# A change to a kernel

A Trainium2 kernel in raw Bass. Each change is traced through the code before it is run; then its result is given, and at the end why.

## The inputs

From the reference program:

~~~python
kernel_name = 'mk_adj_preln_d2_adj_512_28f7ba'
~~~

The reference program's inputs, by name, type and shape:

~~~text
x: float32 [128, 128, 512]
adj: float32 [128, 128]
L0_gnn_b: float32 [128]
L1_gnn_Wq: float32 [512, 512]
L1_gnn_bq: float32 [512]
L1_gnn_Wk: float32 [512, 512]
L1_gnn_bk: float32 [512]
L1_gnn_Wv: float32 [512, 512]
L1_gnn_bv: float32 [512]
~~~

## The kernel

This version passes the check below.

~~~python
from contextlib import ExitStack
import numpy as np
import concourse.bass as bass
from concourse import mybir
ALU = mybir.AluOpType
ACT = mybir.ActivationFunctionType
F32 = mybir.dt.float32
F16 = mybir.dt.float16
U32 = mybir.dt.uint32
AX = mybir.AxisListType
P = 128
H, HD = 8, 64
GROUP = 4
RING = 8
H_SCALE = 2.0 ** 11
W_SCALE = 2.0 ** 14
P_SCALE = 2.0 ** -21
BIAS_SHARE = 2.0 ** -8
EXP_BITS = 0x7F800000
LOAD_AHEAD, MOMENTS_AHEAD, NORM_AHEAD, TURN_AHEAD, PREP_AHEAD, X1_AHEAD = 8, 6, 5, 5, 4, 1
ATTN_BEHIND, OUT_BEHIND, STORE_BEHIND = 5, 6, 7
def graph_layers(nc, x, adj, b0, wq, bq, wk, bk, wv, bv, out):
    B, N, D = x.shape
    assert N == P and D == H * HD and B % (2 * GROUP) == 0
    KC = D // P
    VW = HD + 1
    VP = HD + 2
    with ExitStack() as ctx:
        def sb(name, shape, dt=F32):
            return ctx.enter_context(nc.sbuf_tensor(name, shape, dt))
        def ps(name, shape, dt=F32):
            return ctx.enter_context(nc.psum_tensor(name, shape, dt))
        def sem(name):
            return ctx.enter_context(nc.semaphore(name))
        ident = sb("ident", [P, P])
        ones = sb("ones", [P, P])
        adj_sb = sb("adj_sb", [P, P])
        mask8 = sb("mask8", [P, P])
        adjT = sb("adjT", [P, 2, P], F16)
        w_raw = sb("w_raw", [P, 3, KC, D])
        w16 = sb("w16", [P, 3, 2, KC, D], F16)
        bqk = sb("bqk", [P, 2, KC])
        b0_col = sb("b0_col", [P, 1])
        bv_rows = sb("bv_rows", [P, D])
        peak = sb("peak", [P, 4])
        peak_all = sb("peak_all", [P, 4])
        peak_min = sb("peak_min", [P, 4])
        pow2 = sb("pow2", [P, 4])
        pow2_inv = sb("pow2_inv", [P, 4])
        pow2_inv15 = sb("pow2_inv15", [P, 4])
        pow2_invx = sb("pow2_invx", [P, 4])
        up = sb("up", [P, 4])
        down = sb("down", [P, 4])
        undo = sb("undo", [P, 3])
        redo = sb("redo", [P, 2])
        score_scale = sb("score_scale", [P, 1])
        bqk_peak = sb("bqk_peak", [P, 2])
        w_peak = sb("w_peak", [P, 2])
        bqk_up = sb("bqk_up", [P, 2, KC])
        minus_half = sb("minus_half", [P, 1])
        eps = sb("eps", [P, 1])
        plus_minus = sb("plus_minus", [P, 2])
        x_in = sb("x_in", [P, RING, D])
        xbv = sb("xbv", [P, D])
        x1 = sb("x1", [P, RING, D])
        y = sb("y", [P, 2, D])
        stats = sb("stats", [P, 2, 6])
        mean_var = sb("mean_var", [P, 2, 2])
        var_eps = sb("var_eps", [P, 2, 1])
        inv_std = sb("inv_std", [P, 2, 1])
        h_mul = sb("h_mul", [P, 2, 2])
        h_add = sb("h_add", [P, 2, 1])
        h32 = sb("h32", [P, 2, D])
        h16 = sb("h16", [P, 4, 2, D], F16)
        hT = sb("hT", [P, 2, 2, KC, GROUP, P], F16)
        a_max = sb("a_max", [P, RING, 1])
        c_col = sb("c_col", [P, RING, 1])
        qk32 = sb("qk32", [P, 2, GROUP * P])
        qkT = sb("qkT", [P, 2, 2, 2, KC, GROUP, P], F16)
        v16 = sb("v16", [P, 2, 2, GROUP, H, VP], F16)
        masked = sb("masked", [P, H, P])
        row_max = sb("row_max", [P, H])
        shifted = sb("shifted", [P, H, P])
        probs = sb("probs", [P, H, P])
        probs16 = sb("probs16", [P, 2, H, P], F16)
        probsT = sb("probsT", [P, 2, H, P], F16)
        inv_sum = sb("inv_sum", [P, 2, H // 2])
        out_scale = sb("out_scale", [P, 2, H // 2])
        attn = sb("attn", [P, 2, D])
        proj = ps("proj", [P, 4, 512])
        A_BANK, V_BANK = 2, 3
        sc = ps("sc", [P, 2, 512])
        o_ps = ps("o_ps", [P, 2, 512])
        o_view = o_ps[:, :, 0:H // 2 * VW].rearrange("p t (h e) -> p t h e", e=VW)
        x_loaded = [sem(f"x_loaded{i}") for i in range(RING)]
        y_stored = [sem(f"y_stored{i}") for i in range(2)]
        adj_loaded, bias_loaded = sem("adj_loaded"), sem("bias_loaded")
        w_loaded = [sem(f"w_loaded{j}") for j in range(3)]
        ident_step, pool_const = sem("ident_step"), sem("pool_const")
        peak_done, peak_all_done, scale_step, scale_done = sem("peak_done"), sem("peak_all_done"), sem("scale_step"), sem("scale_done")
        w_peak_done, down_done, undo_done, redo_done, bias_done, score_scale_done = (
            sem("w_peak_done"), sem("down_done"), sem("undo_done"), sem("redo_done"), sem("bias_done"), sem("score_scale_done"))
        mask_done, adjT_ready, heads_done, rests_done = sem("mask_done"), sem("adjT_ready"), sem("heads_done"), sem("rests_done")
        bn_done, mv_done, norm_step, norm_done = sem("bn_done"), sem("mv_done"), sem("norm_step"), sem("norm_done")
        h32_done, h_head_done, h_rest_done = sem("h32_done"), sem("h_head_done"), sem("h_rest_done")
        hT_done = [sem(f"hT_done{i}") for i in range(GROUP)]
        a_ready, a_evac = sem("a_ready"), sem("a_evac")
        qk_ready, qk_evac, qk_head_done, qk_rest_done = sem("qk_ready"), sem("qk_evac"), sem("qk_head_done"), sem("qk_rest_done")
        v_ready, v_head_done, v_evac = sem("v_ready"), sem("v_head_done"), sem("v_evac")
        s_ready, masked_done, max_done, shifted_done, probs_done = (
            sem("s_ready"), sem("masked_done"), sem("max_done"), sem("shifted_done"), sem("probs_done"))
        probs_head_done, probs_rest_done, probsT_done = sem("probs_head_done"), sem("probs_rest_done"), sem("probsT_done")
        o_ready, inv_sum_done, out_scale_done, o_evac = sem("o_ready"), sem("inv_sum_done"), sem("out_scale_done"), sem("o_evac")
        c_done, xc_done, x1_done, y_done = sem("c_done"), sem("xc_done"), sem("x1_done"), sem("y_done")
        def wait(eng, s, count):
            if not isinstance(count, int) or count > 0:
                eng.wait_ge(s, count)
        def in_range(base, k):
            return not isinstance(base, int) or 0 <= base + k < B
        def qk_place(k, u, part):
            return qkT[:, k // GROUP % 2, part, u // KC, u % KC, :, :].rearrange("p g n -> p (g n)")
        MATRICES = (3, 0, 2, 1)
        TAIL = [(B, k) for k in range(-ATTN_BEHIND, 0)]
        pairs_of_banks = (sc, proj[:, 0:2, :])
        def wait_transposed(eng, base, k):
            eng.wait_ge(hT_done[k % GROUP], 4 * (base + k - k % GROUP) + 16)
        def slots(eng, slot, after_first=None):
            for k in range(RING):
                slot(0, k)
                if k == 0 and after_first:
                    after_first()
            with eng.Fori(RING, B - 2 * RING + 1, RING) as base:
                for k in range(RING):
                    slot(base, k)
            for k in range(RING):
                slot(B - RING, k)
        block = ctx.enter_context(nc.Block())
        @block.sync
        def _(sp):
            def load(base, k):
                if in_range(base, k):
                    wait(sp, x1_done, base + k - RING + 1)
                    sp.dma_start(x_in[:, k % RING, :], x[base + k, :, :]).then_inc(x_loaded[k % RING], 16)
            def store(base, k):
                if in_range(base, k):
                    sp.wait_ge(y_done, base + k + 1)
                    sp.dma_start(out[base + k, :, :], y[:, k % 2, :]).then_inc(y_stored[k % 2], 16)
            load(0, 0)
            sp.dma_start(adj_sb[:, :], adj).then_inc(adj_loaded, 16)
            for k in range(1, PREP_AHEAD):
                load(0, k)
            for j, w in ((0, wq), (2, wv), (1, wk)):
                sp.dma_start(w_raw[:, j, :, :], w.rearrange("(c p) n -> p c n", p=P)).then_inc(w_loaded[j], 16)
            for k in range(PREP_AHEAD, LOAD_AHEAD):
                load(0, k)
            def transpose(base, k):
                if in_range(base, k):
                    sp.dma_start_transpose(
                        hT[:, k // GROUP % 2, :, :, k % GROUP, :].rearrange("p s c n -> p (s c) n"),
                        h16[:, k % 4, :, :].rearrange("p s n -> p (s n)")).then_inc(hT_done[k % GROUP], 16)
            def transpose_probs(base, k):
                if in_range(base, k):
                    sp.dma_start_transpose(probsT[:, :, :, :].rearrange("p s h n -> p (s h) n"),
                                           probs16[:, :, :, :].rearrange("p s h n -> p (s h n)")).then_inc(probsT_done, 16)
            def slot(base, k):
                if isinstance(base, int):
                    load(base, k + LOAD_AHEAD)
                else:
                    sp.wait_ge(o_evac, base + k - OUT_BEHIND + 1)
                    sp.dma_start(x_in[:, k % RING, :], x[base + k + LOAD_AHEAD, :, :]).then_inc(x_loaded[k % RING], 16)
                if isinstance(base, int) and in_range(base, k - ATTN_BEHIND):
                    sp.wait_ge(probs_rest_done, base + k - ATTN_BEHIND + 1)
                    wait(sp, o_ready, base + k - ATTN_BEHIND)
                transpose_probs(base, k - ATTN_BEHIND)
                if isinstance(base, int) and in_range(base, k + TURN_AHEAD):
                    m = base + k + TURN_AHEAD
                    sp.wait_ge(h_rest_done, m + 1)
                    wait(sp, qk_ready, 2 * (m - m % GROUP - GROUP))
                    wait(sp, v_ready, m + 1 - 2 * GROUP)
                transpose(base, k + TURN_AHEAD)
                store(base, k - STORE_BEHIND)
            for k in range(TURN_AHEAD):
                sp.wait_ge(h_rest_done, k + 1)
                transpose(0, k)
            slots(sp, slot)
            for k in range(-ATTN_BEHIND, 0):
                sp.wait_ge(probs_rest_done, B + k + 1)
                sp.wait_ge(o_ready, B + k)
                transpose_probs(B, k)
                store(B, k - 2)
            store(B, -2)
            store(B, -1)
            for k in range(2):
                sp.wait_ge(y_stored[k], 16 * (B // 2))
        @block.gpsimd
        def _(pool):
            pool.memset(ident[:, :], 0.0).then_inc(ident_step, 1)
            pool.memset(minus_half[:, :], -0.5).then_inc(pool_const, 1)
            pool.memset(eps[:, :], 1e-5).then_inc(pool_const, 1)
            pool.memset(plus_minus[:, 0:1], H_SCALE).then_inc(pool_const, 1)
            pool.memset(plus_minus[:, 1:2], -H_SCALE).then_inc(pool_const, 1)
            pool.wait_ge(ident_step, 1)
            pool.affine_select(out=ident[:, :], in_=ident[:, :], compare_op=ALU.not_equal, fill=1.0, base=0,
                               pattern=[[-1, P]], channel_multiplier=1).then_inc(ident_step, 1)
            pool.wait_ge(pool_const, 4)
            def norm_scales(base, k):
                if in_range(base, k):
                    r = k % 2
                    m = base + k
                    pool.wait_ge(mv_done, m + 1)
                    pool.tensor_tensor(var_eps[:, r, :], mean_var[:, r, 1:2], eps[:, :], ALU.add).then_inc(norm_step, 1)
                    pool.wait_ge(norm_step, 3 * m + 1)
                    pool.tensor_tensor(inv_std[:, r, :], var_eps[:, r, :], minus_half[:, :],
                                       ALU.pow).then_inc(norm_step, 1)
                    pool.wait_ge(norm_step, 3 * m + 2)
                    wait(pool, h_head_done, m - 1)
                    wait(pool, h32_done, m - 1)
                    pool.tensor_tensor(h_mul[:, r, :], inv_std[:, r, :].to_broadcast([P, 2]), plus_minus[:, :],
                                       ALU.mult).then_inc(norm_step, 1)
                    pool.wait_ge(norm_step, 3 * m + 3)
                    pool.tensor_tensor(h_add[:, r, :], mean_var[:, r, 0:1], h_mul[:, r, 1:2],
                                       ALU.mult).then_inc(norm_done, 1)
            def rest(base, k):
                if in_range(base, k):
                    pool.wait_ge(h32_done, base + k + 1)
                    pool.wait_ge(h_head_done, base + k + 1)
                    if in_range(base, k - 4):
                        pool.wait_ge(a_ready, base + k - 3)
                        wait_transposed(pool, base, k - 4)
                    pool.tensor_tensor(h16[:, k % 4, 1, :], h32[:, k % 2, :], h16[:, k % 4, 0, :],
                                       ALU.subtract).then_inc(h_rest_done, 1)
            def finish(base, k):
                if in_range(base, k):
                    m = base + k
                    pool.wait_ge(o_evac, m + 1)
                    pool.wait_ge(x1_done, m + 1)
                    wait(pool, y_stored[k % 2], (m - k % 2) * 8)
                    pool.tensor_tensor(y[:, k % 2, :], attn[:, k % 2, :], x1[:, k % RING, :],
                                       ALU.add).then_inc(y_done, 1)
            def add_c(base, k):
                if in_range(base, k):
                    m = base + k
                    wait(pool, y_done, m - RING + 1)
                    wait(pool, x1_done, m)
                    pool.tensor_tensor(xbv[:, :], x_in[:, k % RING, :], bv_rows[:, :], ALU.add).then_inc(xc_done, 1)
                    pool.wait_ge(xc_done, m + 1)
                    pool.wait_ge(c_done, m + 1)
                    pool.tensor_tensor(x1[:, k % RING, :], xbv[:, :],
                                       c_col[:, k % RING, :].to_broadcast([P, D]), ALU.add).then_inc(x1_done, 1)
            def qk_rest(base, k, u):
                if in_range(base, k):
                    count = 2 * (base + k) + u % 2 + 1
                    pool.wait_ge(qk_evac, count)
                    pool.wait_ge(qk_head_done, count)
                    pool.tensor_tensor(qk_place(k, u, 1), qk32[:, u % 2, :], qk_place(k, u, 0),
                                       ALU.subtract).then_inc(qk_rest_done, 1)
            def peak_over_rows(i):
                c = MATRICES[i]
                pool.wait_ge(peak_done, i + 1)
                pool.partition_all_reduce(peak_all[:, c:c + 1], peak[:, c:c + 1], P,
                                          bass.bass_isa.ReduceOp.max).then_inc(peak_all_done, 1)
            norm_scales(0, 0)
            peak_over_rows(0)
            norm_scales(0, 1)
            rest(0, 0)
            norm_scales(0, 2)
            rest(0, 1)
            norm_scales(0, 3)
            rest(0, 2)
            peak_over_rows(1)
            rest(0, 3)
            peak_over_rows(2)
            norm_scales(0, 4)
            rest(0, 4)
            norm_scales(0, 5)
            peak_over_rows(3)
            pool.wait_ge(bias_loaded, 64)
            for k in range(X1_AHEAD):
                add_c(0, k)
            assert (NORM_AHEAD, MOMENTS_AHEAD) == (5, 6)
            def slot(base, k):
                u = 2 * (k % GROUP)
                add_c(base, k + X1_AHEAD)
                rest(base, k + NORM_AHEAD)
                qk_rest(base, k, u)
                norm_scales(base, k + MOMENTS_AHEAD)
                qk_rest(base, k, u + 1)
                finish(base, k - OUT_BEHIND)
            slots(pool, slot)
            for k in range(-OUT_BEHIND, 0):
                finish(B, k)
        @block.scalar
        def _(act):
            def normalise(base, k):
                if in_range(base, k):
                    m = base + k
                    act.wait_ge(norm_done, m + 1)
                    wait(act, h_rest_done, m - 1)
                    if in_range(base, k - 4):
                        act.wait_ge(a_ready, m - 3)
                        wait_transposed(act, base, k - 4)
                    args = dict(scale=h_mul[:, k % 2, 0:1], bias=h_add[:, k % 2, :])
                    nc.scalar.activation(h32[:, k % 2, :], x_in[:, k % RING, :], ACT.Relu, **args).then_inc(h32_done, 1)
                    nc.scalar.activation(h16[:, k % 4, 0, :], x_in[:, k % RING, :], ACT.Relu, **args).then_inc(h_head_done, 1)
            def qk_out(base, k, u):
                if in_range(base, k):
                    count = 2 * (base + k) + u % 2 + 1
                    if isinstance(base, int) and base == 0 and k % GROUP % 2 == 0 and k < GROUP:
                        act.wait_ge(bias_done, u // KC + 1)
                    act.wait_ge(qk_ready, count)
                    place = proj[:, u % 2, :]
                    bias = bqk_up[:, u // KC, u % KC:u % KC + 1]
                    nc.scalar.activation(qk_place(k, u, 0), place, ACT.Identity, scale=P_SCALE, bias=bias).then_inc(qk_head_done, 1)
                    wait(act, qk_rest_done, count - 2)
                    nc.scalar.activation(qk32[:, u % 2, :], place, ACT.Identity, scale=P_SCALE, bias=bias).then_inc(qk_evac, 1)
            def v_head(base, k):
                if in_range(base, k):
                    act.wait_ge(v_ready, base + k + 1)
                    nc.scalar.activation(v16[:, 0, k // GROUP % 2, k % GROUP, :, 0:HD],
                                         proj[:, V_BANK, :].rearrange("p (h d) -> p h d", d=HD),
                                         ACT.Copy, scale=P_SCALE).then_inc(v_head_done, 1)
            def exps(base, k):
                if in_range(base, k):
                    m = base + k
                    act.wait_ge(shifted_done, m + 1)
                    wait(act, probsT_done, m * 16)
                    nc.scalar.activation(probs16[:, 0, :, :], shifted[:, :, :], ACT.Exp, scale=HD ** -0.5).then_inc(probs_head_done, 1)
                    wait(act, probs_rest_done, m)
                    nc.scalar.activation(probs[:, :, :], shifted[:, :, :], ACT.Exp, scale=HD ** -0.5).then_inc(probs_done, 1)
            def c_of(base, k):
                if in_range(base, k):
                    m = base + k
                    if isinstance(base, int) and m == 0:
                        act.wait_ge(down_done, 1)
                    act.wait_ge(a_evac, m + 1)
                    wait(act, x1_done, m - RING + 1)
                    nc.scalar.activation(c_col[:, k % RING, :], a_max[:, k % RING, :], ACT.Relu, scale=down[:, 3:4],
                                         bias=b0_col[:, :]).then_inc(c_done, 1)
            def w_head(j, batch):
                act.wait_ge(scale_done, batch + 1)
                nc.scalar.activation(w16[:, j, 0, :, :], w_raw[:, j, :, :], ACT.Identity, scale=up[:, j:j + 1]).then_inc(heads_done, 1)
            act.dma_start(b0_col[:, :], b0.rearrange("(p a) -> p a", a=1)).then_inc(bias_loaded, 16)
            act.dma_start(bqk[:, 0, :], bq.rearrange("(c p) -> p c", p=P), allow_slow_non_contiguous=True).then_inc(bias_loaded, 16)
            act.dma_start(bqk[:, 1, :], bk.rearrange("(c p) -> p c", p=P), allow_slow_non_contiguous=True).then_inc(bias_loaded, 16)
            act.dma_start(bv_rows[:, :], bv.partition_broadcast(P)).then_inc(bias_loaded, 16)
            normalise(0, 0)
            act.wait_ge(scale_done, 1)
            act.wait_ge(adjT_ready, 1)
            nc.scalar.activation(adjT[:, 0, :], proj[:, A_BANK, 0:P], ACT.Identity, scale=up[:, 3:4]).then_inc(heads_done, 1)
            for k in range(1, PREP_AHEAD):
                normalise(0, k)
            w_head(0, 1)
            normalise(0, 4)
            w_head(2, 2)
            act.wait_ge(bias_loaded, 64)
            for k in range(X1_AHEAD):
                c_of(0, k)
            def slot(base, k):
                u = 2 * (k % GROUP)
                v_head(base, k - 1)
                c_of(base, k + X1_AHEAD)
                normalise(base, k + NORM_AHEAD)
                qk_out(base, k, u)
                exps(base, k - ATTN_BEHIND)
                qk_out(base, k, u + 1)
            slots(act, slot, after_first=lambda: w_head(1, 3))
            v_head(B, -1)
            for graph in TAIL:
                exps(*graph)
        @block.vector
        def _(dve):
            def stats_of(base, k):
                if in_range(base, k):
                    m = base + k
                    dve.wait_ge(x_loaded[k % RING], 16 * 1 + (m - k % RING) * 2)
                    nc.vector.bn_stats(stats[:, k % 2, :], x_in[:, k % RING, :]).then_inc(bn_done, 1)
            def moments_wait(base, k):
                if in_range(base, k):
                    dve.wait_ge(bn_done, base + k + 1)
                    wait(dve, norm_done, base + k - 1)
            def moments_of(base, k):
                if in_range(base, k):
                    nc.vector.bn_aggr(mean_var[:, k % 2, :], stats[:, k % 2, :]).then_inc(mv_done, 1)
            def adjacency_out(base, k):
                if in_range(base, k):
                    m = base + k
                    dve.wait_ge(a_ready, m + 1)
                    wait(dve, c_done, m - RING + 1)
                    nc.vector.tensor_reduce(a_max[:, k % RING, :], proj[:, A_BANK, :], AX.X, ALU.max).then_inc(a_evac, 1)
            def v_rest(base, k):
                if in_range(base, k):
                    dve.wait_ge(v_head_done, base + k + 1)
                    nc.vector.scalar_tensor_tensor(
                        v16[:, 1, k // GROUP % 2, k % GROUP, :, 0:HD],
                        proj[:, V_BANK, :].rearrange("p (h d) -> p h d", d=HD), P_SCALE,
                        v16[:, 0, k // GROUP % 2, k % GROUP, :, 0:HD], ALU.mult, ALU.subtract).then_inc(v_evac, 1)
            def probs_rest(base, k):
                if in_range(base, k):
                    dve.wait_ge(probs_head_done, base + k + 1)
                    dve.wait_ge(probs_done, base + k + 1)
                    nc.vector.tensor_tensor(probs16[:, 1, :, :], probs[:, :, :], probs16[:, 0, :, :],
                                            ALU.subtract).then_inc(probs_rest_done, 1)
            def softmax_shift(base, k, banks=sc):
                if in_range(base, k):
                    m = base + k
                    wait(dve, shifted_done, m)
                    dve.wait_ge(s_ready, m + 1)
                    nc.vector.scalar_tensor_tensor(masked[:, :, :], banks[:, :, :].rearrange("p t (h n) -> p (t h) n", n=P),
                                                   score_scale[:, :], mask8[:, :].unsqueeze(1).to_broadcast([P, H, P]),
                                                   ALU.mult, ALU.add).then_inc(masked_done, 1)
                    dve.wait_ge(masked_done, m + 1)
                    nc.vector.tensor_reduce(row_max[:, :], masked[:, :, :], AX.X, ALU.max).then_inc(max_done, 1)
                    dve.wait_ge(max_done, m + 1)
                    wait(dve, probs_done, m)
                    nc.vector.tensor_tensor(shifted[:, :, :], masked[:, :, :],
                                            row_max[:, :].unsqueeze(2).to_broadcast([P, H, P]), ALU.subtract).then_inc(shifted_done, 1)
            def attention_out(base, k):
                if in_range(base, k):
                    m = base + k
                    if in_range(base, k + OUT_BEHIND + NORM_AHEAD):
                        dve.wait_ge(h_rest_done, m + OUT_BEHIND + NORM_AHEAD + 1)
                    dve.wait_ge(o_ready, m + 1)
                    nc.vector.reciprocal(inv_sum[:, :, :], o_view[:, :, :, HD]).then_inc(inv_sum_done, 1)
                    dve.wait_ge(inv_sum_done, m + 1)
                    nc.vector.tensor_scalar(out_scale[:, :, :], inv_sum[:, :, :], undo[:, 2:3], None,
                                            ALU.mult).then_inc(out_scale_done, 1)
                    dve.wait_ge(out_scale_done, m + 1)
                    wait(dve, y_done, m - 1)
                    nc.vector.tensor_tensor(attn[:, k % 2, :].rearrange("p (t h d) -> p t h d", t=2, d=HD),
                                            o_view[:, :, :, 0:HD],
                                            out_scale[:, :, :].unsqueeze(3).to_broadcast([P, 2, H // 2, HD]),
                                            ALU.mult).then_inc(o_evac, 1)
            def moments(k):
                stats_of(0, k)
                moments_wait(0, k)
                moments_of(0, k)
            def w_peak_of(j, i):
                dve.wait_ge(w_loaded[j], 16)
                flat = w_raw[:, j, :, :].rearrange("p c n -> p (c n)")
                if j == 2:
                    nc.vector.tensor_reduce(peak[:, 2:3], flat, AX.X, ALU.max, apply_absolute_value=True).then_inc(peak_done, 1)
                    return
                nc.vector.tensor_reduce(w_peak[:, j:j + 1], flat, AX.X, ALU.max, apply_absolute_value=True).then_inc(w_peak_done, 1)
                dve.wait_ge(w_peak_done, 2 + j)
                nc.vector.scalar_tensor_tensor(peak[:, j:j + 1], bqk_peak[:, j:j + 1], BIAS_SHARE, w_peak[:, j:j + 1],
                                               ALU.mult, ALU.max).then_inc(peak_done, 1)
            def scales_of(i):
                c = slice(MATRICES[i], MATRICES[i] + 1)
                dve.wait_ge(peak_all_done, i + 1)
                nc.vector.tensor_scalar(peak_min[:, c], peak_all[:, c], 2.0 ** -40, None, ALU.max).then_inc(scale_step, 1)
                dve.wait_ge(scale_step, 5 * i + 1)
                nc.vector.tensor_scalar(pow2[:, c].bitcast(U32), peak_min[:, c].bitcast(U32), EXP_BITS, None,
                                        ALU.bitwise_and).then_inc(scale_step, 1)
                dve.wait_ge(scale_step, 5 * i + 2)
                nc.vector.reciprocal(pow2_inv[:, c], pow2[:, c]).then_inc(scale_step, 1)
                dve.wait_ge(scale_step, 5 * i + 3)
                nc.vector.tensor_scalar(pow2_inv15[:, c], pow2_inv[:, c], 1.5, None, ALU.mult).then_inc(scale_step, 1)
                dve.wait_ge(scale_step, 5 * i + 4)
                nc.vector.tensor_scalar(pow2_invx[:, c].bitcast(U32), pow2_inv15[:, c].bitcast(U32), EXP_BITS, None,
                                        ALU.bitwise_and).then_inc(scale_step, 1)
                dve.wait_ge(scale_step, 5 * i + 5)
                nc.vector.tensor_scalar(down[:, c], pow2[:, c], 1.0 / (W_SCALE * H_SCALE), None, ALU.mult).then_inc(down_done, 1)
                nc.vector.tensor_scalar(up[:, c], pow2_invx[:, c], W_SCALE, None, ALU.mult).then_inc(scale_done, 1)
            def projection_scales(j, i):
                dve.wait_ge(down_done, i + 1)
                nc.vector.tensor_scalar(undo[:, j:j + 1], down[:, j:j + 1], 1.0 / P_SCALE, None, ALU.mult).then_inc(undo_done, 1)
                if j < 2:
                    dve.wait_ge(scale_done, i + 1)
                    nc.vector.tensor_scalar(redo[:, j:j + 1], up[:, j:j + 1], H_SCALE * P_SCALE, None, ALU.mult).then_inc(redo_done, 1)
                    dve.wait_ge(redo_done, j + 1)
                    nc.vector.tensor_scalar(bqk_up[:, j, :], bqk[:, j, :], redo[:, j:j + 1], None, ALU.mult).then_inc(bias_done, 1)
            def w_rest(j, i):
                dve.wait_ge(heads_done, i + 1)
                nc.vector.scalar_tensor_tensor(w16[:, j, 1, :, :].rearrange("p c n -> p (c n)"),
                                               w_raw[:, j, :, :].rearrange("p c n -> p (c n)"), up[:, j:j + 1],
                                               w16[:, j, 0, :, :].rearrange("p c n -> p (c n)"),
                                               ALU.mult, ALU.subtract).then_inc(rests_done, 1)
            moments(0)
            dve.wait_ge(adj_loaded, 16)
            nc.vector.tensor_reduce(peak[:, 3:4], adj_sb[:, :], AX.X, ALU.max, apply_absolute_value=True).then_inc(peak_done, 1)
            moments(1)
            scales_of(0)
            moments(2)
            dve.wait_ge(scale_done, 1)
            dve.wait_ge(heads_done, 1)
            nc.vector.scalar_tensor_tensor(adjT[:, 1, :], proj[:, A_BANK, 0:P], up[:, 3:4], adjT[:, 0, :],
                                           ALU.mult, ALU.subtract).then_inc(rests_done, 1)
            nc.vector.tensor_scalar(mask8[:, :], adj_sb[:, :], 0.0, -8e9, ALU.is_equal, ALU.mult).then_inc(mask_done, 1)
            nc.vector.memset(v16[:, 0, :, :, :, HD:VW].rearrange("p a g h e -> p (a g h) e"), 1.0).then_inc(mask_done, 1)
            moments(3)
            dve.wait_ge(bias_loaded, 64)
            nc.vector.tensor_reduce(bqk_peak[:, :], bqk[:, :, :], AX.X, ALU.max, apply_absolute_value=True).then_inc(w_peak_done, 1)
            adjacency_out(0, 0)
            w_peak_of(0, 1)
            adjacency_out(0, 1)
            scales_of(1)
            adjacency_out(0, 2)
            w_peak_of(2, 2)
            w_rest(0, 1)
            projection_scales(0, 1)
            adjacency_out(0, 3)
            moments(4)
            scales_of(2)
            w_peak_of(1, 3)
            w_rest(2, 2)
            projection_scales(2, 2)
            moments(5)
            scales_of(3)
            projection_scales(1, 3)
            dve.wait_ge(mask_done, 2)
            dve.wait_ge(undo_done, 3)
            def k_rest():
                w_rest(1, 3)
                nc.vector.tensor_tensor(score_scale[:, :], undo[:, 0:1], undo[:, 1:2], ALU.mult).then_inc(score_scale_done, 1)
                dve.wait_ge(score_scale_done, 1)
            def slot(base, k):
                softmax_shift(base, k - ATTN_BEHIND)
                v_rest(base, k - 1)
                stats_of(base, k + MOMENTS_AHEAD)
                moments_wait(base, k + MOMENTS_AHEAD)
                adjacency_out(base, k + PREP_AHEAD)
                moments_of(base, k + MOMENTS_AHEAD)
                probs_rest(base, k - ATTN_BEHIND)
                attention_out(base, k - OUT_BEHIND)
            slots(dve, slot, after_first=k_rest)
            v_rest(B, -1)
            softmax_shift(*TAIL[0], pairs_of_banks[0])
            for i, (base, k) in enumerate(TAIL):
                if i + 1 < len(TAIL):
                    softmax_shift(*TAIL[i + 1], pairs_of_banks[(i + 1) % 2])
                probs_rest(base, k)
                attention_out(base, k - 1)
            attention_out(*TAIL[-1])
        @block.tensor
        def _(pe):
            PAIRS = ((0, 0), (0, 1), (1, 0))
            def adjacency(base, k):
                if in_range(base, k):
                    pe.wait_ge(h_rest_done, base + k + 1)
                    wait(pe, a_evac, base + k)
                    for i, (s, t) in enumerate(PAIRS):
                        last = nc.tensor.matmul(proj[:, A_BANK, :], adjT[:, s, :], h16[:, k % 4, t, :],
                                                start=(i == 0), stop=(i == 2))
                    last.then_inc(a_ready, 1)
            def qk_chunk(base, k, u):
                if in_range(base, k):
                    if u == 0:
                        for i in range(GROUP):
                            wait_transposed(pe, base, k + i)
                    if isinstance(base, int) and base == 0 and k < GROUP:
                        pe.wait_ge(rests_done, 2 if u < KC else 4)
                    wait(pe, qk_evac, 2 * (base + k) - 1 + u % 2)
                    j, col = u // KC, u % KC
                    for c in range(KC):
                        for i, (s, t) in enumerate(PAIRS):
                            last = nc.tensor.matmul(proj[:, u % 2, :], w16[:, j, s, c, col * P:(col + 1) * P],
                                                    hT[:, k // GROUP % 2, t, c, :, :].rearrange("p g n -> p (g n)"),
                                                    start=(c == 0 and i == 0), stop=(c == KC - 1 and i == 2))
                    last.then_inc(qk_ready, 1)
            def v_rows(base, k):
                if in_range(base, k):
                    if isinstance(base, int) and base + k == 0:
                        pe.wait_ge(rests_done, 3)
                    wait(pe, v_evac, base + k)
                    for c in range(KC):
                        for i, (s, t) in enumerate(PAIRS):
                            last = nc.tensor.matmul(proj[:, V_BANK, :], hT[:, k // GROUP % 2, s, c, k % GROUP, :],
                                                    w16[:, 2, t, c, :], start=(c == 0 and i == 0),
                                                    stop=(c == KC - 1 and i == 2))
                    last.then_inc(v_ready, 1)
            def scores(base, k, banks=sc):
                if in_range(base, k):
                    m = base + k
                    pe.wait_ge(qk_rest_done, 2 * (m - k % GROUP + GROUP))
                    if banks is sc:
                        wait(pe, masked_done, m)
                    for c in range(KC):
                        for i, (s, t) in enumerate(PAIRS):
                            for half in range(2):
                                rows = slice(half * HD, half * HD + HD)
                                last = nc.tensor.matmul(banks[:, half, c * P:(c + 1) * P],
                                                        qkT[rows, k // GROUP % 2, s, 0, c, k % GROUP, :],
                                                        qkT[rows, k // GROUP % 2, t, 1, c, k % GROUP, :],
                                                        start=(i == 0), stop=(i == 2))
                    last.then_inc(s_ready, 1)
            def probs_times_v(base, k):
                if in_range(base, k):
                    m = base + k
                    pe.wait_ge(probsT_done, (m + 1) * 16)
                    pe.wait_ge(v_evac, m + 1)
                    wait(pe, o_evac, m)
                    for h in range(H):
                        for i, (s, t) in enumerate(PAIRS):
                            w = HD if t else VW
                            last = nc.tensor.matmul(o_view[:, h // 4, h % 4, 0:w], probsT[:, s, h % 2 * 4 + h // 2, :],
                                                    v16[:, t, k // GROUP % 2, k % GROUP, h, 0:w],
                                                    start=(i == 0), stop=(i == 2))
                    last.then_inc(o_ready, 1)
            pe.wait_ge(ident_step, 2)
            pe.wait_ge(adj_loaded, 16)
            nc.tensor.transpose(proj[:, A_BANK, 0:P], adj_sb[:, :], ident[:, :]).then_inc(adjT_ready, 1)
            pe.wait_ge(rests_done, 1)
            for k in range(PREP_AHEAD):
                adjacency(0, k)
            def slot(base, k):
                u = 2 * (k % GROUP)
                scores(base, k - ATTN_BEHIND)
                qk_chunk(base, k, u)
                qk_chunk(base, k, u + 1)
                probs_times_v(base, k - OUT_BEHIND)
                adjacency(base, k + PREP_AHEAD)
                v_rows(base, k)
            slots(pe, slot)
            scores(*TAIL[0])
            pe.wait_ge(qk_evac, 2 * B)
            scores(*TAIL[1], pairs_of_banks[1])
            probs_times_v(B, -OUT_BEHIND)
            for i, (base, k) in enumerate(TAIL):
                if i + 2 < len(TAIL):
                    pe.wait_ge(masked_done, base + k + 1)
                    scores(*TAIL[i + 2], pairs_of_banks[i % 2])
                probs_times_v(base, k)
_INS = ["x", "adj", "L0_gnn_b", "L1_gnn_Wq", "L1_gnn_bq", "L1_gnn_Wk", "L1_gnn_bk", "L1_gnn_Wv", "L1_gnn_bv"]
def kernel(**inputs):
    import concourse.bacc as _bacc
    from concourse.bass_utils import run_bass_kernel_spmd as _run
    nc = _bacc.Bacc("TRN2", target_bir_lowering=False, num_devices=1)
    arrays, args = {}, []
    for name in _INS:
        a = np.ascontiguousarray(inputs[name])
        arrays[f"in_{name}"] = a
        args.append(nc.dram_tensor(f"in_{name}", a.shape, mybir.dt.from_np(a.dtype), kind="ExternalInput").ap())
    out = nc.dram_tensor("out_x", inputs["x"].shape, F32, kind="ExternalOutput").ap()
    graph_layers(nc, *args, out)
    r = _run(nc, [arrays], core_ids=[0])
    return r.results[0]["out_x"]
~~~

## The check

Each version is built for the chip and then run in the instruction-level simulator with its race detector on. The run must end, and the outputs must be finite and agree with the reference within bounds. A version can fail by a data race, a semaphore race, a deadlock, NaN or inf, wrong values, a read of memory that it has not written, or a refusal by the build. The simulator fills memory that was never written with NaN and refuses most reads of bytes that still belong to an earlier tile.

## Change 1, to the kernel above

~~~diff
--- before.py
+++ after.py
@@ -82,8 +82,8 @@
         row_max = sb("row_max", [P, H])
         shifted = sb("shifted", [P, H, P])
         probs = sb("probs", [P, H, P])
-        probs16 = sb("probs16", [P, 2, H, P], F16)
-        probsT = sb("probsT", [P, 2, H, P], F16)
+        probs16 = sb("probs16", [P, 2, 2, H, P], F16)
+        probsT = sb("probsT", [P, 2, 2, H, P], F16)
         inv_sum = sb("inv_sum", [P, 2, H // 2])
         out_scale = sb("out_scale", [P, 2, H // 2])
         attn = sb("attn", [P, 2, D])
@@ -155,37 +155,29 @@
                 load(0, k)
             def transpose(base, k):
                 if in_range(base, k):
+                    m = base + k
+                    sp.wait_ge(h_rest_done, m + 1)
+                    wait(sp, qk_ready, 2 * (m - m % GROUP - GROUP))
+                    wait(sp, v_ready, m + 1 - 2 * GROUP)
                     sp.dma_start_transpose(
                         hT[:, k // GROUP % 2, :, :, k % GROUP, :].rearrange("p s c n -> p (s c) n"),
                         h16[:, k % 4, :, :].rearrange("p s n -> p (s n)")).then_inc(hT_done[k % GROUP], 16)
             def transpose_probs(base, k):
                 if in_range(base, k):
-                    sp.dma_start_transpose(probsT[:, :, :, :].rearrange("p s h n -> p (s h) n"),
-                                           probs16[:, :, :, :].rearrange("p s h n -> p (s h n)")).then_inc(probsT_done, 16)
+                    sp.wait_ge(probs_rest_done, base + k + 1)
+                    wait(sp, o_ready, base + k - 1)
+                    sp.dma_start_transpose(probsT[:, k % 2, :, :, :].rearrange("p s h n -> p (s h) n"),
+                                           probs16[:, k % 2, :, :, :].rearrange("p s h n -> p (s h n)")).then_inc(probsT_done, 16)
             def slot(base, k):
-                if isinstance(base, int):
-                    load(base, k + LOAD_AHEAD)
-                else:
-                    sp.wait_ge(o_evac, base + k - OUT_BEHIND + 1)
-                    sp.dma_start(x_in[:, k % RING, :], x[base + k + LOAD_AHEAD, :, :]).then_inc(x_loaded[k % RING], 16)
-                if isinstance(base, int) and in_range(base, k - ATTN_BEHIND):
-                    sp.wait_ge(probs_rest_done, base + k - ATTN_BEHIND + 1)
-                    wait(sp, o_ready, base + k - ATTN_BEHIND)
                 transpose_probs(base, k - ATTN_BEHIND)
-                if isinstance(base, int) and in_range(base, k + TURN_AHEAD):
-                    m = base + k + TURN_AHEAD
-                    sp.wait_ge(h_rest_done, m + 1)
-                    wait(sp, qk_ready, 2 * (m - m % GROUP - GROUP))
-                    wait(sp, v_ready, m + 1 - 2 * GROUP)
+                load(base, k + LOAD_AHEAD)
                 transpose(base, k + TURN_AHEAD)
                 store(base, k - STORE_BEHIND)
             for k in range(TURN_AHEAD):
-                sp.wait_ge(h_rest_done, k + 1)
                 transpose(0, k)
-            slots(sp, slot)
+            for k in range(B):
+                slot(0, k)
             for k in range(-ATTN_BEHIND, 0):
-                sp.wait_ge(probs_rest_done, B + k + 1)
-                sp.wait_ge(o_ready, B + k)
                 transpose_probs(B, k)
                 store(B, k - 2)
             store(B, -2)
@@ -323,8 +315,8 @@
                 if in_range(base, k):
                     m = base + k
                     act.wait_ge(shifted_done, m + 1)
-                    wait(act, probsT_done, m * 16)
-                    nc.scalar.activation(probs16[:, 0, :, :], shifted[:, :, :], ACT.Exp, scale=HD ** -0.5).then_inc(probs_head_done, 1)
+                    wait(act, probsT_done, (m - 1) * 16)
+                    nc.scalar.activation(probs16[:, k % 2, 0, :, :], shifted[:, :, :], ACT.Exp, scale=HD ** -0.5).then_inc(probs_head_done, 1)
                     wait(act, probs_rest_done, m)
                     nc.scalar.activation(probs[:, :, :], shifted[:, :, :], ACT.Exp, scale=HD ** -0.5).then_inc(probs_done, 1)
             def c_of(base, k):
@@ -398,7 +390,7 @@
                 if in_range(base, k):
                     dve.wait_ge(probs_head_done, base + k + 1)
                     dve.wait_ge(probs_done, base + k + 1)
-                    nc.vector.tensor_tensor(probs16[:, 1, :, :], probs[:, :, :], probs16[:, 0, :, :],
+                    nc.vector.tensor_tensor(probs16[:, k % 2, 1, :, :], probs[:, :, :], probs16[:, k % 2, 0, :, :],
                                             ALU.subtract).then_inc(probs_rest_done, 1)
             def softmax_shift(base, k, banks=sc):
                 if in_range(base, k):
@@ -417,8 +409,6 @@
             def attention_out(base, k):
                 if in_range(base, k):
                     m = base + k
-                    if in_range(base, k + OUT_BEHIND + NORM_AHEAD):
-                        dve.wait_ge(h_rest_done, m + OUT_BEHIND + NORM_AHEAD + 1)
                     dve.wait_ge(o_ready, m + 1)
                     nc.vector.reciprocal(inv_sum[:, :, :], o_view[:, :, :, HD]).then_inc(inv_sum_done, 1)
                     dve.wait_ge(inv_sum_done, m + 1)
@@ -518,9 +508,9 @@
                 v_rest(base, k - 1)
                 stats_of(base, k + MOMENTS_AHEAD)
                 moments_wait(base, k + MOMENTS_AHEAD)
+                probs_rest(base, k - ATTN_BEHIND)
                 adjacency_out(base, k + PREP_AHEAD)
                 moments_of(base, k + MOMENTS_AHEAD)
-                probs_rest(base, k - ATTN_BEHIND)
                 attention_out(base, k - OUT_BEHIND)
             slots(dve, slot, after_first=k_rest)
             v_rest(B, -1)
@@ -592,7 +582,7 @@
                     for h in range(H):
                         for i, (s, t) in enumerate(PAIRS):
                             w = HD if t else VW
-                            last = nc.tensor.matmul(o_view[:, h // 4, h % 4, 0:w], probsT[:, s, h % 2 * 4 + h // 2, :],
+                            last = nc.tensor.matmul(o_view[:, h // 4, h % 4, 0:w], probsT[:, k % 2, s, h % 2 * 4 + h // 2, :],
                                                     v16[:, t, k // GROUP % 2, k % GROUP, h, 0:w],
                                                     start=(i == 0), stop=(i == 2))
                     last.then_inc(o_ready, 1)
~~~

### Trace

1. The hunks, in order.
 - `probs16` and `probsT` gain a parity axis: [P, 2, 2, H, P] in F16, twice the bytes.
 - `transpose` on SP now carries its own waits on `h_rest_done`, `qk_ready` and `v_ready`.
 - `transpose_probs` waits on `probs_rest_done` and on `o_ready` at `base + k - 1`, where the count was `base + k`. It uses slot `k % 2` and still increments `probsT_done`.
 - SP's slot: the `o_evac` wait before loads goes, and probs transposes come before loads. `slots` becomes an unrolled `for k in range(B)`.
 - The SP tail loses its two waits, which are now inside `transpose_probs`.
 - `exps` waits `probsT_done` at `(m - 1) * 16` and writes slot `k % 2`.
 - `probs_rest` uses slot `k % 2`.
 - `attention_out` loses its `h_rest_done` wait.
 - In the Vector slot, `probs_rest` moves ahead of `adjacency_out`.
 - `probs_times_v` reads `probsT[:, k % 2, ...]`.

2. Space. Each of the two tensors goes from 4096 to 8192 bytes per partition.
 - Constants and weights: 2048 (four 512-byte squares) + 512 `adjT` + 24576 `w_raw` + 24576 `w16` + 2048 `bv_rows` = 53760.
 - Rings: `x_in` 16384, `xbv` 2048, `x1` 16384, `y` 4096, `h32` 4096, `h16` 8192, `hT` 16384, giving 121344.
 - `qk32` 4096, `qkT` 32768, `v16` 16896, giving 175104.
 - `masked`, `shifted`, `probs` 12288; `probs16` and `probsT` 16384; `attn` 4096, giving 207872.
 - Small columns add 532, so 208404.
 The Trainium skill's SBUF page gives about 208 KiB usable. About 4,400 bytes remain, and rounding some thirty small tensors to 32 bytes stays under that.

3. Loads. Does dropping `o_evac` free an `x_in` slot too early? `load(0, k + 8)` waits `x1_done >= k + 1`. `add_c(k)` waits `c_done`, that waits `a_evac`, that waits `a_ready`, that waits `h_rest_done >= k + 1`, which follows `h32_done` and `h_head_done`. `bn_stats` precedes through `mv_done` and `norm_done`. Every reader of graph k is finished.

4. Hidden-state transposes. The removed wait in `attention_out` fed SP's old loop, which transposed without waiting. SP now has `sp.wait_ge(h_rest_done, m + 1)` directly. Can two transposes share one `hT_done` semaphore in flight? Transpose m + 4 needs `rest(m + 4)`, which runs `wait_transposed(pool, base, k - 4)`, so m has landed. That closes.

5. Deadlock. SP slot k first waits `probs_rest(k-5)`, produced in Vector slot k. Its needs: `stats_of(k+6)`, loaded in SP slot k-2; `scores(k-5)` in PE slot k, with that slot's `qk_chunk` needing at most transpose k+3 from SP slot k-2; `normalise(k+5)`, whose `norm_done` comes from Pool slot k-1. `store(k-7)` needs `finish(k-7)` from Pool slot k-1. No need points to a later SP instruction.

6. Slot reuse of `probsT`. Transpose m writes slot m % 2, last read by `probs_times_v(m-2)`. `o_ready >= m - 1` counts graphs 0 to m-2 as finished, so the data overwrite is ordered. For m = 2 the wait is 1, graph 0 done. Shapes match: each side of the DMA still covers 2*H*128 columns.

7. Can two probs transposes be in flight on the one `probsT_done`? In the old code transpose m waited `o_ready >= m`. That needs `probs_times_v(m-1)`, which waits `pe.wait_ge(probsT_done, (m + 1) * 16)` with m-1 in place of m, so transpose m-1 had landed. The new count `m - 1` only shows transposes up to m-2 landed. Another chain must be found or excluded.

8. Chains from transpose m-1 to the issue of transpose m, with `OUT_BEHIND` 6 and `ATTN_BEHIND` 5. Transpose m sits in SP slot m+5 and waits `probs_rest_done >= m + 1`.
 - Vector: `probs_rest(m)` is in slot m+5. The last `attention_out` before it, in slot m+4, is graph m-2, needing `o_ready >= m - 1`. `adjacency_out(m+9)` would have needed PE's `adjacency(m+9)`, queued after `probs_times_v(m-1)`, but it now stands after `probs_rest`. `v_rest(m+4)` needs `v_rows(m+4)`, which is PE slot m+4, after `probs_times_v(m-2)` only.
 - PE: slot m+5 runs `scores(m)` and both chunks before `probs_times_v(m-1)`. So `shifted` for m does not imply it.
 - ScalarE: `exps(m)` waits `probsT_done >= (m - 1) * 16`, transposes up to m-2.
 - SP between the two: `load(m+12)` needs `x1_done >= m + 5`; `transpose(m+9)` needs `h_rest_done >= m + 10`, from Pool slot m+4, whose last `finish` before it is m-3, and whose `a_ready >= m + 6` is PE slot m+1; `v_ready >= m + 2` is PE slot m+1; `store(m-3)` needs `y_done >= m - 2`, a `finish` of m-3.
 None includes the landing of transpose m-1.

9. Numbers. For m = 1: transpose 0 issues in SP slot 5. In slot 6, transpose 1 waits `probs_rest_done >= 2` and `wait(sp, o_ready, 0)`, which emits nothing. PE's `probs_times_v(0)` waits `probsT_done >= 16`. Both DMAs may be adding to it: 15 from the first plus 1 from the second meets the wait. For m = 10, PE waits 160 for transpose 9 while transpose 10 adds to the same count; the known floor is `o_ready >= 9`, so 144. The tail has the same order, `probs_rest(k)` before `attention_out(k - 1)`.

10. Does the shared SP queue order those increments? The Trainium skill's DMA page says completion is not FIFO per issuing engine, and that two DMAs in flight on one semaphore let a wait pass early. So the queue does not close it. Parity gives the buffers two slots, yet the semaphore stays single, unlike `hT_done` or `y_stored`.

11. `exps(m)` has the same weakness: its count (m-1)*16 can be met by part of transpose m-1 while m-2 is still reading the `probs16` slot it rewrites. The data hazards follow from the semaphore fault, since by nominal counts the accesses are ordered.

12. Weighing: space, loads, hidden transposes and progress hold. The fault met first should be the ambiguous wait on `probsT_done`, present from the second graph on; a data race would be its consequence. A semaphore race is the forecast.

Verdict before the run: it fails with a semaphore race (chance of passing: 10 in 100).

### Result

The version failed with a semaphore race.

~~~text
SemaphoreRace: SP (I-107) increments semaphore 158:probsT_done from 16 to 32 and is not ordered after PE (I-4265)'s wait for it >= 16, which can be met by SP (I-99) (incremented it to 16) and also by this update: on hardware the wait may pass after either.
~~~

## Trying a fix

Steps 7 and 9 found this: I-99 is transpose 0, I-107 transpose 1, and I-4265 the wait of `probs_times_v(0)` for 16. Each parity slot needs its own completion semaphore; restoring the old `o_ready` count would undo the overlap. The wait in `exps`, step 11, needs the same split.

~~~diff
--- before.py
+++ after.py
@@ -110,5 +110,6 @@
         s_ready, masked_done, max_done, shifted_done, probs_done = (
             sem("s_ready"), sem("masked_done"), sem("max_done"), sem("shifted_done"), sem("probs_done"))
-        probs_head_done, probs_rest_done, probsT_done = sem("probs_head_done"), sem("probs_rest_done"), sem("probsT_done")
+        probs_head_done, probs_rest_done = sem("probs_head_done"), sem("probs_rest_done")
+        probsT_done = [sem(f"probsT_done{i}") for i in range(2)]
         o_ready, inv_sum_done, out_scale_done, o_evac = sem("o_ready"), sem("inv_sum_done"), sem("out_scale_done"), sem("o_evac")
         c_done, xc_done, x1_done, y_done = sem("c_done"), sem("xc_done"), sem("x1_done"), sem("y_done")
@@ -168,5 +169,5 @@
                     wait(sp, o_ready, base + k - 1)
                     sp.dma_start_transpose(probsT[:, k % 2, :, :, :].rearrange("p s h n -> p (s h) n"),
-                                           probs16[:, k % 2, :, :, :].rearrange("p s h n -> p (s h n)")).then_inc(probsT_done, 16)
+                                           probs16[:, k % 2, :, :, :].rearrange("p s h n -> p (s h n)")).then_inc(probsT_done[k % 2], 16)
             def slot(base, k):
                 transpose_probs(base, k - ATTN_BEHIND)
@@ -316,5 +317,5 @@
                     m = base + k
                     act.wait_ge(shifted_done, m + 1)
-                    wait(act, probsT_done, (m - 1) * 16)
+                    wait(act, probsT_done[k % 2], (m - k % 2) * 8)
                     nc.scalar.activation(probs16[:, k % 2, 0, :, :], shifted[:, :, :], ACT.Exp, scale=HD ** -0.5).then_inc(probs_head_done, 1)
                     wait(act, probs_rest_done, m)
@@ -577,5 +578,5 @@
                 if in_range(base, k):
                     m = base + k
-                    pe.wait_ge(probsT_done, (m + 1) * 16)
+                    pe.wait_ge(probsT_done[k % 2], (m - k % 2) * 8 + 16)
                     pe.wait_ge(v_evac, m + 1)
                     wait(pe, o_evac, m)
~~~

Transpose m waits `o_ready >= m - 1`, so `probs_times_v(m-2)` has already waited for the previous transpose of that parity. PE's count for m is 16 * (m // 2 + 1) and that of `exps` is 16 * (m // 2). Both bases and B are even, so k % 2 is the graph's parity. One more semaphore is needed, and no SBUF. A hidden hazard from the removed waits remains possible, but the chains through `x1_done` and `h_rest_done` appear closed. Chance of passing: 89 in 100.

The patched version passed the check.

The run confirms the recounted waits and shows no race or deadlock behind the first fault in the simulator; the patched version was not run on a chip. The patch cures the fault: each of the two semaphores has at most one probs transpose in flight. It gives up no overlap or part of change 1 and costs one semaphore. The `exps` wait is recounted too. No run tested the other hunks of change 1 alone, so none is proven.

## Why change 1 failed

A DMA's completion is up to 16 separate increments, so two DMAs in flight on one semaphore can jointly meet a wait before the first has landed. The rule is from the Trainium skill's DMA page.

Before change 1, `o_ready` at m protected the unrolled slots and the tail. `o_evac` at m protected the `Fori` loop, since `attention_out(m-1)` itself waits for `o_ready`.

A chip can be harmed: the skill reports stale reads measured on trn2 from this sharing.

The trace in hindsight. The forecast was right. Step 7 decided it by setting the new `o_ready` count against PE's `probsT_done` wait. Step 8 excluded the other chains, and step 9 gave the two transposes and the wait for 16; the 32 it did not state. Recounted, the 208404 bytes of step 2, the slot offsets of step 8 and the 160 and 144 of step 9 hold. Step 7 is inexact on one point: in the old `Fori` loop SP waited for `o_evac` at m, not `o_ready`, though the one implies the other and the conclusion stands. The patched version keeps the buffers, loads and slot order of change 1, so its pass supports steps 2 to 6 within the simulator.

To carry over. When a change doubles a buffer and relaxes the wait before the DMA that fills it, check whether two of those DMAs can now be in flight on one completion semaphore while a wait on it counts only the earlier one. A second buffer slot does not separate their counts.
